# A change to a kernel

A Trainium2 kernel in Tile for eight cores. Each change is traced through the code before it is run; then its result is given, and at the end why.

## The inputs

From the reference program:

~~~python
kernel_name = 'mk_macaron_d1_jaxref_r8_b7d470'
_drawn_inputs = setup_float32
def setup_float32(seed: int=0):
    np.random.seed(seed)
    _w = jnp.asarray
    def _L0_attn_setup():
        import jax, jax.numpy as jnp
        import numpy as np
        B, T, C = (4, 512, 128)
        H = 16
        D = C // H
        W_SCALE = 0.02
        key = jax.random.key(0)
        ks = jax.random.split(key, 9)
        inp = {'x': jax.random.normal(ks[0], (B, T, C), dtype=jnp.float32)}
        for i, nm in enumerate(['q', 'k', 'v', 'o']):
            inp[f'W{nm}'] = jax.random.normal(ks[1 + i], (C, C), dtype=jnp.float32) * W_SCALE
            inp[f'b{nm}'] = jnp.zeros((C,), dtype=jnp.float32)
        return inp
    _L0_attn_in = _L0_attn_setup()
    def _L0_ffn_setup():
        import jax, jax.numpy as jnp
        import numpy as np
        E = 8
        K = 2
        CAP_FACTOR = 1.0
        key = jax.random.key(0)
        k0, k1, k2, k3 = jax.random.split(key, 4)
        B, S, M, H = (4, 256, 128, 512)
        x = jax.random.normal(k0, (B, S, M), jnp.float32)
        wg = jax.random.normal(k1, (M, E), jnp.float32) * 0.02
        w1 = jax.random.normal(k2, (E, M, H), jnp.float32) * 0.02
        b1 = jnp.zeros((E, H), jnp.float32)
        w2 = jax.random.normal(k3, (E, H, M), jnp.float32) * 0.02
        b2 = jnp.zeros((E, M), jnp.float32)
        return {'x': x, 'wg': wg, 'w1': w1, 'b1': b1, 'w2': w2, 'b2': b2}
    _L0_ffn_in = _L0_ffn_setup()
    _d = {'L0_attn_x': _L0_attn_in['x'], 'L0_attn_Wq': _L0_attn_in['Wq'], 'L0_attn_bq': _L0_attn_in['bq'], 'L0_attn_Wk': _L0_attn_in['Wk'], 'L0_attn_bk': _L0_attn_in['bk'], 'L0_attn_Wv': _L0_attn_in['Wv'], 'L0_attn_bv': _L0_attn_in['bv'], 'L0_attn_Wo': _L0_attn_in['Wo'], 'L0_attn_bo': _L0_attn_in['bo'], 'L0_ffn_wg': _L0_ffn_in['wg'], 'L0_ffn_w1': _L0_ffn_in['w1'], 'L0_ffn_b1': _L0_ffn_in['b1'], 'L0_ffn_w2': _L0_ffn_in['w2'], 'L0_ffn_b2': _L0_ffn_in['b2']}
    _x0 = _d['L0_attn_x']
    _d['L0_attn_x'] = jax.random.normal(jax.random.fold_in(jax.random.key(0), 1), (8, 512, 128), dtype=_x0.dtype)
    del _x0
    return _d
def setup_float32(seed=0):
    import zlib
    import numpy as np
    out = dict(_drawn_inputs(seed))
    spreads = {'L0_attn_bq': (0.0, 2.0),
     'L0_attn_bk': (0.0, 2.0),
     'L0_attn_bv': (0.0, 0.369),
     'L0_attn_bo': (0.0, 0.1),
     'L0_ffn_b1': (0.0, 0.381),
     'L0_ffn_b2': (0.0, 0.1)}
    factors = {'L0_attn_Wq': 37.826, 'L0_attn_Wk': 23.844, 'L0_attn_Wv': 8.0}
    for name, (base, spread) in spreads.items():
        noise = np.random.default_rng([zlib.crc32(name.encode()), seed]).standard_normal(out[name].shape)
        drawn = base * np.exp(spread * noise) if base else spread * noise
        out[name] = jnp.asarray(drawn.astype(out[name].dtype))
    for name, factor in factors.items():
        out[name] = (out[name] * factor).astype(out[name].dtype)
    return out
def setup_inputs():
    return {k: jnp.asarray(v).astype(jnp.bfloat16) for k, v in setup_float32(0).items()}
~~~

## The kernel

This version passes the check below.

~~~python
import ml_dtypes
import numpy as np
import concourse.bass as bass
from concourse import mybir
from concourse.kernels.custom_comms.mesh import tile_mesh_allgather_device
BF = mybir.dt.bfloat16
F32 = mybir.dt.float32
ALU = mybir.AluOpType
ACTF = mybir.ActivationFunctionType
AX = mybir.AxisListType
GROUPS = [list(range(8))]
CAP = 1024.0
def input_shard_spec():
    return {"L0_attn_x": (("core_a", "core_b", "hbm"), None, None)}
def bc(ap, axis, n):
    a = ap.unsqueeze(axis)
    shape = list(a.shape)
    shape[axis] = n
    return a.to_broadcast(shape)
def kernel(tc, ins, outs):
    nc = tc.nc
    x, out = ins["L0_attn_x"], outs[0]
    p = np.arange(128)
    ident = np.eye(128)
    lstr = (p[:, None] < p[None, :]).astype(np.float64)
    blk16 = ((p[:, None] // 8) == np.arange(16)[None, :]).astype(np.float64)
    bmask = ((p[:, None] // 8) == (p[None, :] // 8)).astype(np.float64)
    fold = np.eye(128)
    fold[127, :] = -1.0
    fold[:, 127] = 0.0
    ctab = nc.inline_tensor(
        np.concatenate([ident, fold, lstr, bmask, blk16], 1).astype(ml_dtypes.bfloat16), name="ctab"
    )
    lt = np.zeros((8, 8, 128), np.float32)
    for me in range(8):
        lt[me, :me, :] = 1.0
    ltab = nc.inline_tensor(lt.astype(ml_dtypes.bfloat16), name="ltab")
    with (
        tc.sbuf_pool(name="const", bufs=1) as cp,
        tc.sbuf_pool(name="work", bufs=1) as wp,
        tc.sbuf_pool(name="hp", bufs=6) as hp,
        tc.sbuf_pool(name="prp", bufs=4) as prp,
        tc.psum_pool(name="pu", bufs=4) as pu,
        tc.psum_pool(name="py", bufs=2) as py,
        tc.psum_pool(name="pm", bufs=2) as pm,
    ):
        x_bf = cp.tile([128, 4, 128], BF, name="x_bf")
        xr = x[:, :, :].rearrange("b (p j) c -> p (b j) c", p=128)
        ct = cp.tile([128, 528], BF, name="ct")
        wg = cp.tile([128, 8], BF, name="wg")
        w1r = cp.tile([128, 8, 512], BF, name="w1r")
        w1 = cp.tile([128, 8, 512], BF, name="w1")
        w2 = cp.tile([128, 8, 4, 128], BF, name="w2")
        wraw = cp.tile([128, 4, 128], BF, name="wraw")
        w1v = ins["L0_ffn_w1"][:, :, :].rearrange("e c h -> c e h")
        w2v = ins["L0_ffn_w2"][:, :, :].rearrange("e (p k) c -> p e k c", k=4)
        nc.sync.dma_start(out=x_bf[:, 0:2, :], in_=xr[:, 0:2, :])
        nc.scalar.dma_start(out=x_bf[:, 2:4, :], in_=xr[:, 2:4, :])
        nc.sync.dma_start(out=ct[:], in_=ctab[:, :])
        nc.scalar.dma_start(out=wg[:], in_=ins["L0_ffn_wg"][:, :])
        nc.scalar.preload_act_table_set("natural_log_exp_and_others")
        for e in (slice(0, 1), slice(1, 2), slice(2, 4), slice(4, 6), slice(6, 8)):
            nc.sync.dma_start(out=w1r[:, e, :], in_=w1v[:, e, :])
        idn, fld, lst, bm, b16 = ct[:, 0:128], ct[:, 128:256], ct[:, 256:384], ct[:, 384:512], ct[:, 512:528]
        pid = nc.gpsimd.partition_id()
        lme = cp.tile([8, 128], BF, name="lme")
        nc.gpsimd.dma_start(out=lme[:], in_=ltab[bass.ds(pid, 1), :, :].rearrange("o r p -> (o r) p"))
        b2s = cp.tile([8, 128], BF, name="b2s")
        nc.sync.dma_start(out=w1[127:128, :, :], in_=ins["L0_ffn_b1"][:, :].unsqueeze(0))
        nc.sync.dma_start(out=b2s[:], in_=ins["L0_ffn_b2"][:, :])
        nc.sync.dma_start(out=w2[:, 0:2, :, :], in_=w2v[:, 0:2, :, :])
        bkv = cp.tile([2, 256], BF, name="bkv")
        nc.gpsimd.memset(bkv[:, 0:128], 1.0)
        nc.gpsimd.memset(bkv[:, 128:256], 0.0)
        bq2 = cp.tile([2, 128], BF, name="bq2")
        nc.gpsimd.memset(bq2[:], 1.0)
        bo = cp.tile([1, 128], BF, name="bo")
        hold = cp.tile([1, 32], BF, name="hold")
        def late_loads(cnt):
            nc.sync.dma_start(out=hold[:], in_=cnt)
            nc.sync.dma_start(out=w2[:, 2:4, :, :], in_=w2v[:, 2:4, :, :])
            nc.sync.dma_start(out=w2[:, 4:8, :, :], in_=w2v[:, 4:8, :, :])
            for i, n in enumerate("qkvo"):
                nc.sync.dma_start(out=wraw[:, i, :], in_=ins["L0_attn_W" + n][:, :])
            nc.sync.dma_start(out=bkv[0:1, 0:128], in_=ins["L0_attn_bk"][:].unsqueeze(0))
            nc.sync.dma_start(out=bkv[0:1, 128:256], in_=ins["L0_attn_bv"][:].unsqueeze(0))
            nc.sync.dma_start(out=bq2[0:1, :], in_=ins["L0_attn_bq"][:].unsqueeze(0))
            nc.sync.dma_start(out=bo[:], in_=ins["L0_attn_bo"][:].unsqueeze(0))
        junk = cp.tile([128, 512], BF, name="junk")
        nc.vector.memset(junk[:], 1.0)
        one2 = cp.tile([2, 512], BF, name="one2")
        nc.vector.memset(one2[:], 1.0)
        onec = cp.tile([128, 1], BF, name="onec")
        nc.vector.memset(onec[:], 1.0)
        one8 = cp.tile([8, 128], BF, name="one8")
        nc.vector.memset(one8[:], 1.0)
        epsr = cp.tile([1, 8], BF, name="epsr")
        for e in range(8):
            nc.vector.memset(epsr[:, e : e + 1], -1e-7 * e)
        e127 = cp.tile([1, 128], BF, name="e127")
        nc.vector.memset(e127[:], 0.0)
        nc.vector.memset(e127[:, 127:128], 1.0)
        epst = cp.tile([128, 1], F32, name="epst")
        nc.vector.memset(epst[:], 1e-5)
        neg1 = cp.tile([128, 1], F32, name="neg1")
        nc.vector.memset(neg1[:], -1.0)
        H0, H1 = slice(0, 2), slice(2, 4)
        G3, Q2, Q3 = slice(0, 3), slice(2, 3), slice(3, 4)
        UNITS = [(js, e) for js in (H0, Q2, Q3) for e in range(8)]
        xnf = []
        for i in range(2):
            t = wp.tile([128, 4, 128], BF, name="xnf%d" % i)
            nc.gpsimd.memset(t[:, :, 127:128], 1.0)
            xnf.append(t)
        class Norm:
            def __init__(self, xin, xn, tg, ncol):
                self.xin, self.xn, self.tg, self.ncol = xin, xn, tg, ncol
                self.st = wp.tile([128, 4, 6], F32, name="st" + tg)
                self.mv = wp.tile([128, 4, 2], F32, name="mv" + tg)
                self.lg = wp.tile([128, 4], F32, name="lg" + tg)
                self.rs = wp.tile([128, 4], F32, name="rs" + tg)
                self.xt = wp.tile([128, 4, 128], BF, name="xt" + tg)
            def moments(self, js, src=None):
                for j in range(js.start, js.stop):
                    nc.vector.bn_stats(self.st[:, j, :], self.xin[:, j, :] if src is None else src[:, j - js.start, :])
            def scales(self, js):
                for j in range(js.start, js.stop):
                    nc.vector.bn_aggr(self.mv[:, j, :], self.st[:, j, :])
                nc.scalar.activation(self.lg[:, js], self.mv[:, js, 1], ACTF.Ln, bias=epst[:])
                nc.scalar.activation(self.rs[:, js], self.lg[:, js], ACTF.Exp, scale=-0.5)
            def stats(self, js, src=None):
                self.moments(js, src)
                self.scales(js)
            def normalise(self, js, src=None):
                for j in range(js.start, js.stop):
                    x_j = self.xin[:, j, 0 : self.ncol] if src is None else src[:, j - js.start, 0 : self.ncol]
                    nc.vector.tensor_scalar(
                        self.xn[:, j, 0 : self.ncol], x_j,
                        self.mv[:, j, 0:1], self.rs[:, j : j + 1], ALU.subtract, ALU.mult,
                    )
            def transpose(self, js, on_act=False):
                n = js.stop - js.start
                tp = pm.tile([128, n, 128], BF, name="tp", tag="m")
                for j in range(js.start, js.stop):
                    nc.tensor.transpose(tp[:, j - js.start, :], self.xn[:, j, :], idn)
                if on_act:
                    nc.scalar.activation(self.xt[:, js, :], tp[:], ACTF.Copy)
                else:
                    nc.vector.tensor_copy(self.xt[:, js, :], tp[:])
            def apply(self, js, on_act=False):
                self.normalise(js)
                self.transpose(js, on_act)
        class Ffn:
            def __init__(self, xin, nrm, tg, res, dve_relu):
                self.xin, self.xt, self.tg, self.res = xin, nrm.xt, tg, res
                self.w1k = w1[:].rearrange("c e (p k) -> c e k p", k=4)
                self.hs = {}
                self.first = []
                self.dve_relu = dve_relu
                self.ys = {}
                self.mx = wp.tile([128, 4, 8], F32, name="mx" + tg)
                self.acc = wp.tile([128, 4, 128], F32, name="acc" + tg)
                self.lps = None
            def logits(self, js):
                if self.lps is None:
                    self.lps = pm.tile([128, 4, 8], F32, name="lps" + self.tg, tag="m")
                for j in range(js.start, js.stop):
                    nc.tensor.matmul(self.lps[:, j, :], lhsT=self.xt[:, j, :], rhs=wgf[:, 0:8], start=True, stop=False)
                    nc.tensor.matmul(self.lps[:, j, :], lhsT=self.xt[:, j, :], rhs=wgf[:, 8:16], start=False, stop=True)
                for j in range(js.start, js.stop):
                    nc.vector.max(self.mx[:, j, :], self.lps[:, j, :])
            def counts(self):
                tg, mx = self.tg, self.mx
                M = wp.tile([128, 4, 2, 8], BF, name="M" + tg)
                self.M = M
                nc.vector.tensor_tensor(M[:], bc(self.lps[:], 2, 2), bc(mx[:, :, 0:2], 3, 8), ALU.is_equal)
                Mf = M[:].rearrange("p j k e -> p j (k e)")
                self.Mf = Mf
                cps = pm.tile([1, 2, 16], F32, name="cps", tag="m")
                for i in range(2):
                    nc.tensor.matmul(cps[:], lhsT=onec[:], rhs=Mf[:, 2 * i : 2 * i + 2, :], start=(i == 0), stop=(i == 1))
                cnt = wp.tile([1, 32], BF, name="cnt" + tg)
                nc.vector.tensor_copy(cnt[:], cps[:].rearrange("p i f -> p (i f)"))
                every = wp.tile([8, 32], BF, name="every" + tg)
                self.every, self.cnt = every, cnt
                with tc.collective(replica_groups=GROUPS, shared_outs=[every[:]], sems=1) as cc:
                    (recv,) = cc.sems
                    inc = cc.remote_dma_broadcast_einops(
                        every[:], cnt[:], remote_sem=recv, repeat="R p f -> S (R p) f"
                    )
                    cc.wait_inc(recv, inc, acquire=[every[:]])
            def ratio(self):
                tg, mx = self.tg, self.mx
                self.d = wp.tile([128, 4], F32, name="d" + tg)
                self.ex = wp.tile([128, 4], F32, name="ex" + tg)
                nc.vector.tensor_tensor(self.d[:], mx[:, :, 1], mx[:, :, 0], ALU.subtract)
                nc.scalar.activation(self.ex[:], self.d[:], ACTF.Exp)
            def weights(self):
                tg, d, ex = self.tg, self.d, self.ex
                g = wp.tile([128, 4, 2], F32, name="g" + tg)
                nc.vector.tensor_scalar(d[:], ex[:], 1.0, 2.0, ALU.add, ALU.mult)
                nc.vector.reciprocal(g[:, :, 0], d[:])
                nc.vector.tensor_tensor(g[:, :, 1], g[:, :, 0], ex[:], ALU.mult)
                self.MG = wp.tile([128, 4, 2, 8], F32, name="MG" + tg)
                nc.vector.tensor_tensor(self.MG[:], self.M[:], bc(g[:], 3, 8), ALU.mult)
            def positions(self):
                Mf = self.Mf
                self.pos = pm.tile([128, 4, 16], F32, name="pos", tag="m")
                for j in range(4):
                    nc.tensor.matmul(self.pos[:], lhsT=lst, rhs=bc(Mf[:, j, :], 1, 4), start=(j == 0), stop=False)
                for j in range(3):
                    nc.tensor.matmul(self.pos[:, j + 1 : 4, :], lhsT=idn, rhs=bc(Mf[:, j, :], 1, 3 - j), start=False, stop=False)
            def gates(self):
                tg, every, pos = self.tg, self.every, self.pos
                for i in range(2):
                    nc.tensor.matmul(pos[:], lhsT=lme[:], rhs=bc(every[:, 16 * i : 16 * i + 16], 1, 4), start=False, stop=False)
                    nc.tensor.matmul(
                        pos[:, :, 8:16], lhsT=one8[:], rhs=bc(every[:, 16 * i : 16 * i + 8], 1, 4), start=False, stop=(i == 1)
                    )
                V = wp.tile([128, 4, 16], F32, name="V" + tg)
                nc.vector.scalar_tensor_tensor(
                    V[:], pos[:], CAP, self.MG[:].rearrange("p j k e -> p j (k e)"), ALU.is_lt, ALU.mult
                )
                self.G = wp.tile([128, 4, 8], F32, name="G" + tg)
                nc.vector.tensor_tensor(self.G[:], V[:, :, 0:8], V[:, :, 8:16], ALU.add)
                self.Gb = wp.tile([128, 4, 8], BF, name="Gb" + tg)
                nc.vector.tensor_tensor(self.Gb[:], V[:, :, 0:8], V[:, :, 8:16], ALU.add)
            def bias2a(self):
                gtp = pm.tile([8, 4, 128], F32, name="gtp", tag="m")
                for j in range(4):
                    nc.tensor.matmul(gtp[:, j, :], lhsT=self.Gb[:, j, :], rhs=idn, start=True, stop=True)
                self.gt = wp.tile([8, 4, 128], BF, name="gt" + self.tg)
                nc.scalar.activation(self.gt[:], gtp[:], ACTF.Copy)
            def bias2b(self):
                bps = pm.tile([128, 4, 128], F32, name="bps", tag="m")
                for j in range(4):
                    nc.tensor.matmul(bps[:, j, :], lhsT=self.gt[:, j, :], rhs=b2s[:], start=True, stop=True)
                nc.vector.tensor_tensor(self.acc[:], bps[:], self.xin[:], ALU.add)
            def up(self, u):
                js, e = UNITS[u]
                n = js.stop - js.start
                h = hp.tile([128, 4, 128 * n], BF, name="h", tag="h")
                self.hs[u] = h
                rhs = self.xt[:, js, :].rearrange("c j t -> c (j t)")
                kk = 4 // n
                for a in range(n):
                    ps = pu.tile([128, kk, 128 * n], F32, name="ups", tag="u")
                    for k in range(kk):
                        nc.tensor.matmul(ps[:, k, :], lhsT=self.w1k[:, e, kk * a + k, :], rhs=rhs, start=True, stop=True)
                    if a == n - 1 and u in self.dve_relu:
                        nc.vector.tensor_scalar(h[:, kk * a : kk * a + kk, :], ps[:], 0.0, None, ALU.max)
                    else:
                        nc.scalar.activation(h[:, kk * a : kk * a + kk, :], ps[:], ACTF.Relu)
            def down(self, u):
                js, e = UNITS[u]
                n = js.stop - js.start
                y = py.tile([128, n, 128], F32, name="y", tag="y")
                self.ys[u] = y
                for j in range(n):
                    for k in range(4):
                        nc.tensor.matmul(
                            y[:, j, :], lhsT=self.hs[u][:, k, 128 * j : 128 * j + 128], rhs=w2[:, e, k, :],
                            start=(k == 0), stop=(k == 3),
                        )
            def combine(self, u):
                js, e = UNITS[u]
                n = js.stop - js.start
                y = self.ys[u]
                if n == 1 or e >= 6:
                    for i in range(n):
                        j = js.start + i
                        nc.vector.scalar_tensor_tensor(
                            (self.res if e == 7 else self.acc)[:, j, :], y[:, i, :], self.G[:, j, e : e + 1],
                            self.acc[:, j, :], ALU.mult, ALU.add,
                        )
                else:
                    pr = prp.tile([128, n, 128], F32, name="pr", tag="pr")
                    nc.vector.tensor_tensor(pr[:], y[:], bc(self.G[:, js, e], 2, 128), ALU.mult)
                    if u <= 1:
                        self.first.append(pr)
                    else:
                        self.gather(js, pr)
            def gather(self, js, pr):
                nc.gpsimd.tensor_tensor(self.acc[:, js, :], self.acc[:, js, :], pr[:], ALU.add)
            def run(self, n0, hook):
                self.weights()
                self.positions()
                done = 0
                def lower(upto):
                    nonlocal done
                    while done < 24 and done <= upto:
                        self.down(done)
                        if done == 2:
                            self.bias2b()
                            for pr in self.first:
                                self.gather(H0, pr)
                        self.combine(done)
                        hook("down", done)
                        if done == 0:
                            self.bias2a()
                        done += 1
                for u in range(n0, 24):
                    self.up(u)
                    hook("up", u)
                    if u == n0:
                        self.gates()
                    else:
                        lower(min(u - 2 if u < 10 else u - 3, done + 1))
                hook("last", 23)
                lower(23)
        ENG = {mybir.EngineType.SP, mybir.EngineType.PE, mybir.EngineType.Activation, mybir.EngineType.DVE}
        with tc.manual_schedule(engines=ENG):
            def keep_warm(n):
                warm = py.tile([128, 512], F32, name="warm", tag="y")
                for i in range(n):
                    nc.tensor.matmul(warm[:], lhsT=junk[:, 0:128], rhs=junk[:], start=True, stop=True)
            def tick_over(n):
                warm = py.tile([128, 512], F32, name="warm", tag="y")
                for i in range(n):
                    nc.tensor.matmul(warm[:, 0:128], lhsT=junk[:, 0:128], rhs=junk[:, 0:128], start=True, stop=True)
            keep_warm(6)
            n1 = Norm(x_bf, xnf[0], "1", 127)
            n1.stats(H0)
            n1.stats(H1)
            wgp = pm.tile([128, 8], F32, name="wgp", tag="m")
            nc.tensor.matmul(wgp[:], lhsT=e127[:], rhs=epsr[:], start=True, stop=False)
            nc.tensor.matmul(wgp[:], lhsT=fld, rhs=wg[:], start=False, stop=True)
            tick_over(4)
            wgf = cp.tile([128, 16], BF, name="wgf")
            x1 = wp.tile([128, 4, 128], F32, name="x1")
            f1 = Ffn(x_bf, n1, "1", x1, ())
            def fold_w1(e, on_act):
                wps = pm.tile([128, 512], F32, name="wps", tag="m")
                nc.tensor.matmul(wps[:], lhsT=fld, rhs=w1r[:, e, :], start=True, stop=True)
                if on_act:
                    nc.scalar.activation(w1[0:127, e, :], wps[0:127, :], ACTF.Copy)
                else:
                    nc.vector.tensor_copy(w1[0:127, e, :], wps[0:127, :])
            n1.normalise(H0)
            n1.normalise(H1)
            nc.vector.tensor_copy(wgf[:, 0:8], wgp[:])
            nc.vector.tensor_tensor(wgf[:, 8:16], wgp[:], wgf[:, 0:8], ALU.subtract)
            n1.transpose(H0, True)
            tick_over(3)
            fold_w1(0, True)
            n1.transpose(H1)
            tick_over(4)
            f1.logits(H0)
            fold_w1(1, True)
            f1.logits(H1)
            f1.ratio()
            f1.up(0)
            f1.counts()
            late_loads(f1.cnt[:])
            fold_w1(2, False)
            tick_over(4)
            def fold_rest(u):
                if u <= 5:
                    fold_w1(u + 2, False)
            xn2 = wp.tile([128, 4, 128], BF, name="xn2")
            n2 = Norm(x1, xn2, "2", 128)
            xt2 = n2.xt
            fq = wp.tile([128, 512], BF, name="fq")
            eq = wp.tile([128, 512], F32, name="eq")
            rq = wp.tile([128, 512], F32, name="rq")
            fk = wp.tile([128, 4, 128], BF, name="fk")
            ek = wp.tile([128, 4, 128], F32, name="ek")
            rk = wp.tile([128, 4, 128], F32, name="rk")
            vv = wp.tile([128, 4, 144], BF, name="vv")
            nc.gpsimd.memset(vv[:, :, 128:144], 1.0)
            wt = cp.tile([128, 4, 128], BF, name="wt")
            def prep_attn():
                wps = pm.tile([128, 4, 128], BF, name="wtp", tag="m")
                for i in range(4):
                    nc.tensor.transpose(wps[:, i, :], wraw[:, i, :], idn)
                nc.scalar.activation(wt[:], wps[:], ACTF.Copy)
            kq = {}
            def project(js, pools):
                n = js.stop - js.start
                kp, vp, qp = (p.tile([128, n, 128], F32, name="kvq", tag=t) for p, t in pools)
                for i in range(n):
                    nc.tensor.matmul(kp[:, i, :], lhsT=one2[:, 0:128], rhs=bkv[:, 0:128], start=(i == 0), stop=False)
                    nc.tensor.matmul(vp[:, i, :], lhsT=one2[:, 0:128], rhs=bkv[:, 128:256], start=(i == 0), stop=False)
                nc.tensor.matmul(qp[:], lhsT=bq2[:], rhs=one2[:, 0 : 128 * n], start=True, stop=False)
                kq[js.start] = kp, vp, qp[:].rearrange("c j t -> c (j t)")
            def project2(js):
                kp, vp, qp = kq[js.start]
                for w, y in ((1, kp), (2, vp)):
                    for j in range(js.start, js.stop):
                        nc.tensor.matmul(
                            y[:, j - js.start, :], lhsT=xt2[:, j, :], rhs=wt[:, w, :], start=False, stop=(j == js.stop - 1)
                        )
                nc.tensor.matmul(qp, lhsT=wt[:, 0, :], rhs=xt2[:, js, :].rearrange("c j t -> c (j t)"), start=False, stop=True)
            def phi_k1(js):
                kp, vp, qp = kq[js.start]
                nc.vector.tensor_scalar(rk[:, js, :], kp[:], 1.0, None, ALU.min)
                nc.scalar.activation(ek[:, js, :], rk[:, js, :], ACTF.Exp, bias=neg1[:])
            def phi_k2(js):
                nc.vector.tensor_tensor(fk[:, js, :], ek[:, js, :], kq[js.start][0][:], ALU.max)
            def copy_v(js):
                nc.scalar.activation(vv[:, js, 0:128], kq[js.start][1][:], ACTF.Copy)
            def phi_q1(js):
                qp = kq[js.start][2]
                ts = slice(128 * js.start, 128 * js.stop)
                nc.scalar.activation(rq[:, ts], qp, ACTF.Relu, bias=1.0, scale=-1.0)
            def phi_qe(js):
                ts = slice(128 * js.start, 128 * js.stop)
                nc.scalar.activation(eq[:, ts], rq[:, ts], ACTF.Exp, scale=-1.0)
            def phi_q2(js):
                ts = slice(128 * js.start, 128 * js.stop)
                nc.vector.tensor_tensor(fq[:, ts], eq[:, ts], kq[js.start][2], ALU.max)
            spun = {}
            def spin(n):
                if "t" not in spun:
                    spun["t"] = pm.tile([128, 512], F32, name="spun", tag="m")
                for i in range(n):
                    nc.tensor.matmul(spun["t"][:, 0:128], lhsT=junk[:, 0:128], rhs=junk[:, 0:128], start=True, stop=True)
            x1h = wp.tile([128, 4, 128], BF, name="x1h")
            x1l = wp.tile([128, 4, 128], BF, name="x1l")
            def split(js):
                nc.gpsimd.tensor_copy(x1h[:, js, :], x1[:, js, :])
                nc.gpsimd.tensor_tensor(x1l[:, js, :], x1[:, js, :], x1h[:, js, :], ALU.subtract)
            def hook1(what, u):
                if what == "up":
                    if u <= 5:
                        fold_w1(u + 2, False)
                    if u == 8:
                        prep_attn()
                    if u == 11:
                        n2.normalise(H0)
                    if u == 13:
                        n2.transpose(H0)
                    if u == 20:
                        n2.normalise(Q2)
                    if u == 22:
                        n2.transpose(Q2)
                elif what == "down":
                    if u == 7:
                        n2.stats(H0)
                    if u == 15:
                        n2.stats(Q2)
                    if u == 22:
                        phi_k1(G3)
                        copy_v(G3)
                        phi_q1(G3)
                        split(G3)
                else:
                    project(G3, ((pu, "u"), (pu, "u"), (pu, "u")))
                    project2(G3)
            aps = {}
            def out_bias(js):
                aps[js.start] = py.tile([128, 2, 128], F32, name="aps", tag="y")
                y = aps[js.start][:]
                nc.tensor.matmul(y, lhsT=idn, rhs=x1h[:, js, :], start=True, stop=False)
                nc.tensor.matmul(y, lhsT=idn, rhs=x1l[:, js, :], start=False, stop=False)
                for i in range(2):
                    nc.tensor.matmul(y[:, i, :], lhsT=one2[0:1, 0:128], rhs=bo[:], start=False, stop=False)
            f1.run(1, hook1)
            n2.stats(Q3)
            phi_k2(G3)
            phi_qe(G3)
            spin(14)
            out_bias(H0)
            n2.normalise(Q3)
            phi_q2(G3)
            project(Q3, ((pu, "u"), (pu, "u"), (pu, "u")))
            n2.transpose(Q3, True)
            split(Q3)
            spin(5)
            project2(Q3)
            phi_k1(Q3)
            copy_v(Q3)
            phi_k2(Q3)
            phi_q1(Q3)
            phi_qe(Q3)
            out_bias(H1)
            spin(6)
            kv = pm.tile([128, 144], F32, name="kv", tag="m")
            for j in range(4):
                nc.tensor.matmul(kv[:], lhsT=fk[:, j, :], rhs=vv[:, j, :], start=(j == 0), stop=(j == 3))
            kvm = wp.tile([128, 144], BF, name="kvm")
            nc.vector.tensor_tensor(kvm[:], kv[:], ct[:, 384:528], ALU.mult)
            phi_q2(Q3)
            spin(4)
            o = wp.tile([128, 4, 128], BF, name="o")
            den = wp.tile([128, 4, 16], F32, name="den")
            rden = wp.tile([128, 4, 16], F32, name="rden")
            ot = wp.tile([128, 4, 128], BF, name="ot")
            x2 = wp.tile([128, 4, 128], F32, name="x2")
            n3 = Norm(x2, xnf[1], "3", 127)
            x3 = wp.tile([128, 4, 128], BF, name="x3")
            f2 = Ffn(x2, n3, "3", x3, ())
            nps = {}
            def numden(js):
                nps[js.start] = pu.tile([128, 2, 144], F32, name="nps", tag="u")
                for i in range(2):
                    j = js.start + i
                    nc.tensor.matmul(
                        nps[js.start][:, i, :], lhsT=fq[:, 128 * j : 128 * j + 128], rhs=kvm[:],
                        start=True, stop=True,
                    )
            def divide(js):
                np_ = nps[js.start]
                nc.vector.tensor_scalar(den[:, js, :], np_[:, :, 128:144], 1e-6, None, ALU.max)
                nc.vector.reciprocal(rden[:, js, :], den[:, js, :])
                nc.vector.tensor_tensor(
                    o[:, js, :].rearrange("p j (h e) -> p j h e", h=16),
                    np_[:, :, 0:128].rearrange("p j (h e) -> p j h e", h=16),
                    bc(rden[:, js, :], 3, 8),
                    ALU.mult,
                )
            def turn(js):
                otp = pm.tile([128, 2, 128], BF, name="otp", tag="m")
                for i in range(2):
                    nc.tensor.transpose(otp[:, i, :], o[:, js.start + i, :], idn)
                nc.scalar.activation(ot[:, js, :], otp[:], ACTF.Copy)
            def out_proj(js):
                for i in range(2):
                    nc.tensor.matmul(
                        aps[js.start][:, i, :], lhsT=ot[:, js.start + i, :], rhs=wt[:, 3, :], start=False, stop=(i == 1)
                    )
            def norm3(js):
                n3.normalise(js, aps[js.start])
                nc.scalar.activation(x2[:, js, :], aps[js.start][:], ACTF.Copy)
            numden(H0)
            numden(H1)
            divide(H0)
            spin(8)
            turn(H0)
            divide(H1)
            spin(5)
            out_proj(H0)
            n3.stats(H0, aps[0])
            turn(H1)
            spin(4)
            out_proj(H1)
            n3.moments(H1, aps[2])
            norm3(H0)
            n3.scales(H1)
            spin(12)
            n3.transpose(H0, True)
            norm3(H1)
            spin(5)
            f2.logits(H0)
            f2.up(0)
            f2.up(1)
            n3.transpose(H1)
            f2.logits(H1)
            f2.ratio()
            f2.up(2)
            f2.counts()
            spun.clear()
            ov = out[:, :, :].rearrange("r (p j) c -> p r j c", p=128)
            def send(js):
                n = js.stop - js.start
                got = cp.tile([128, 8, 128 * n], BF, name="got%d" % js.start)
                tile_mesh_allgather_device(
                    tc, got[:], x3[:, js, :].rearrange("p j c -> p (j c)"), "R p f -> S p R f", replica_groups=GROUPS
                )
                nc.sync.dma_start(out=ov[:, :, js, :], in_=got[:].rearrange("p r (j c) -> p r j c", j=n))
            def hook2(what, u):
                if what == "down" and u == 7:
                    send(H0)
                if what == "down" and u == 15:
                    send(Q2)
            f2.run(3, hook2)
            send(Q3)
~~~

## The check

Each version is built for the chip and then run in the instruction-level simulator with its race detector on. The run must end, and the outputs must be finite and agree with the reference within bounds. A version can fail by a data race, a semaphore race, a deadlock, NaN or inf, wrong values, a read of memory that it has not written, or a refusal by the build. The simulator fills memory that was never written with NaN and refuses most reads of bytes that still belong to an earlier tile. Tile gives a tile its slot at its first write; tiles of one tag take their slots in the order in which the code first writes them, while other ready work may be reordered; a deadlock over slots is found when the kernel is built. The race detector takes semaphore waits and drains, with what follows from them, as order. Queue order serves between TensorE's matmuls and transposes, except in the row-tile case below; on another engine it does not order a compute instruction's write after an earlier compute instruction's read, whatever the distance. It also counts as data races, when nothing orders them, two engines on one PSUM bank and 32-partition quadrant, reads included; two matmuls from different row tiles of one tiling mode into one bank and quadrant; and two Pool instructions in which different Q7 cores both read or both write the same 16 partitions, the cores being counted from each operand's start partition. A wait on an engine's compute instruction covers its earlier compute instructions. Most reads of SBUF or PSUM bytes last written under another tensor's name are refused, padding included.

## Change 1, to the kernel above

~~~diff
--- before.py
+++ after.py
@@ -305,7 +305,7 @@
                     if u == n0:
                         self.gates()
                     else:
-                        lower(min(u - 2 if u < 10 else u - 3, done + 1))
+                        lower(min(u - 2 if u < 9 or u > 21 else u - 3, done + 1))
                 hook("last", 23)
                 lower(23)
         ENG = {mybir.EngineType.SP, mybir.EngineType.PE, mybir.EngineType.Activation, mybir.EngineType.DVE}
@@ -394,18 +394,18 @@
             def phi_k1(js):
                 kp, vp, qp = kq[js.start]
                 nc.vector.tensor_scalar(rk[:, js, :], kp[:], 1.0, None, ALU.min)
+            def phi_ke(js):
                 nc.scalar.activation(ek[:, js, :], rk[:, js, :], ACTF.Exp, bias=neg1[:])
             def phi_k2(js):
                 nc.vector.tensor_tensor(fk[:, js, :], ek[:, js, :], kq[js.start][0][:], ALU.max)
             def copy_v(js):
                 nc.scalar.activation(vv[:, js, 0:128], kq[js.start][1][:], ACTF.Copy)
             def phi_q1(js):
-                qp = kq[js.start][2]
                 ts = slice(128 * js.start, 128 * js.stop)
-                nc.scalar.activation(rq[:, ts], qp, ACTF.Relu, bias=1.0, scale=-1.0)
+                nc.vector.tensor_scalar(rq[:, ts], kq[js.start][2], 1.0, None, ALU.min)
             def phi_qe(js):
                 ts = slice(128 * js.start, 128 * js.stop)
-                nc.scalar.activation(eq[:, ts], rq[:, ts], ACTF.Exp, scale=-1.0)
+                nc.scalar.activation(eq[:, ts], rq[:, ts], ACTF.Exp, bias=neg1[:])
             def phi_q2(js):
                 ts = slice(128 * js.start, 128 * js.stop)
                 nc.vector.tensor_tensor(fq[:, ts], eq[:, ts], kq[js.start][2], ALU.max)
@@ -426,27 +426,27 @@
                         fold_w1(u + 2, False)
                     if u == 8:
                         prep_attn()
-                    if u == 11:
+                    if u == 10:
+                        n2.scales(H0)
+                    if u == 12:
                         n2.normalise(H0)
-                    if u == 13:
+                    if u == 14:
                         n2.transpose(H0)
-                    if u == 20:
+                    if u == 19:
+                        n2.scales(Q2)
+                    if u == 21:
                         n2.normalise(Q2)
-                    if u == 22:
+                    if u == 23:
                         n2.transpose(Q2)
                 elif what == "down":
                     if u == 7:
-                        n2.stats(H0)
+                        n2.moments(H0)
+                        split(H0)
                     if u == 15:
-                        n2.stats(Q2)
-                    if u == 22:
-                        phi_k1(G3)
-                        copy_v(G3)
-                        phi_q1(G3)
-                        split(G3)
+                        n2.moments(Q2)
+                        split(Q2)
                 else:
                     project(G3, ((pu, "u"), (pu, "u"), (pu, "u")))
-                    project2(G3)
             aps = {}
             def out_bias(js):
                 aps[js.start] = py.tile([128, 2, 128], F32, name="aps", tag="y")
@@ -456,20 +456,27 @@
                 for i in range(2):
                     nc.tensor.matmul(y[:, i, :], lhsT=one2[0:1, 0:128], rhs=bo[:], start=False, stop=False)
             f1.run(1, hook1)
-            n2.stats(Q3)
-            phi_k2(G3)
-            phi_qe(G3)
-            spin(14)
+            n2.moments(Q3)
+            project2(G3)
+            n2.scales(Q3)
+            phi_k1(G3)
+            phi_ke(G3)
+            spin(10)
             out_bias(H0)
             n2.normalise(Q3)
-            phi_q2(G3)
-            project(Q3, ((pu, "u"), (pu, "u"), (pu, "u")))
             n2.transpose(Q3, True)
             split(Q3)
-            spin(5)
+            phi_q1(G3)
+            phi_qe(G3)
+            phi_k2(G3)
+            copy_v(G3)
+            project(Q3, ((pm, "m"), (pu, "u"), (pu, "u")))
+            spin(2)
             project2(Q3)
             phi_k1(Q3)
+            phi_ke(Q3)
             copy_v(Q3)
+            phi_q2(G3)
             phi_k2(Q3)
             phi_q1(Q3)
             phi_qe(Q3)
@@ -519,8 +526,7 @@
                     nc.tensor.matmul(
                         aps[js.start][:, i, :], lhsT=ot[:, js.start + i, :], rhs=wt[:, 3, :], start=False, stop=(i == 1)
                     )
-            def norm3(js):
-                n3.normalise(js, aps[js.start])
+            def keep_x2(js):
                 nc.scalar.activation(x2[:, js, :], aps[js.start][:], ACTF.Copy)
             numden(H0)
             numden(H1)
@@ -530,25 +536,27 @@
             divide(H1)
             spin(5)
             out_proj(H0)
+            turn(H1)
             n3.stats(H0, aps[0])
-            turn(H1)
             spin(4)
             out_proj(H1)
             n3.moments(H1, aps[2])
-            norm3(H0)
+            n3.normalise(H0, aps[0])
+            spin(10)
+            n3.transpose(H0, True)
             n3.scales(H1)
-            spin(12)
-            n3.transpose(H0, True)
-            norm3(H1)
-            spin(5)
+            spin(4)
             f2.logits(H0)
             f2.up(0)
+            n3.normalise(H1, aps[2])
             f2.up(1)
             n3.transpose(H1)
             f2.logits(H1)
             f2.ratio()
             f2.up(2)
             f2.counts()
+            keep_x2(H0)
+            keep_x2(H1)
             spun.clear()
             ov = out[:, :, :].rearrange("r (p j) c -> p r j c", p=128)
             def send(js):
~~~

### Trace

1. The diff, hunk by hunk.
- `lower(min(u - 2 if u < 9 or u > 21 else u - 3, done + 1))`: alters when each `down`, `combine` and "down" hook is traced, in both FFNs. It touches the order of py tag "y" tiles.
- `phi_k1` loses its Exp to the new `phi_ke` (rk, ek).
- `phi_q1` moves from ScalarE to VectorE and writes min(q, 1) to rq. `phi_qe` takes `bias=neg1[:]`.
- `hook1`: stats are split into `moments` on "down" 7 and 15 and `scales` on "up" 10 and 19. Normalise and transpose shift to 12, 14, 21 and 23. `split` goes per part, and `project2(G3)` leaves "last". It touches n2's st, mv, lg, rs.
- After `f1.run`: the phi order changes, and the Q3 kp moves to pm tag "m".
- `norm3` becomes `keep_x2`, placed after `f2.counts()`. Normalise is called directly, and H1's is later.

2. The pipeline loop comes first. In `run` each trip is `self.up(u)`, then `hook("up", u)`, then either `self.gates()` or `lower(...)`. The "up" hook therefore precedes that trip's `lower`. For f1, n0 = 1.
- u = 1: gates, done = 0.
- u = 2: min(0, 1) = 0, so down 0 is traced and done = 1.
- u = 3: min(1, 2) = 1, so down 1 is traced and done = 2.
- The same pattern holds to u = 8: min(6, 7) = 6, so down 6 is traced and done = 7.
- u = 9: 9 is not below 9, so u - 3 = 6. The argument is min(6, 8) = 6 and done = 7 exceeds it, so nothing is lowered.
- u = 10: min(7, 8) = 7, so down 7 is traced, but only after `hook("up", 10)`.
- u = 18: down 15. u = 21: down 18, done = 19.
- u = 22: min(20, 20) = 20, so downs 19 and 20. u = 23: down 21. The final `lower(23)` gives 22 and 23.
Under the old line u = 9 gave u - 2 = 7, so down 7 fell in trip 9.

3. Does `n2.scales(H0)` find its statistics? The new hook has `if u == 10: n2.scales(H0)` under "up", and `if u == 7: n2.moments(H0)` under "down". By step 2, both fall in trip 10, with the "up" hook first. `scales` runs `nc.vector.bn_aggr(self.mv[:, j, :], self.st[:, j, :])` for j = 0, 1.

The only writer of n2's st is `bn_stats(self.st[:, j, :], ...)` in `moments`. The tile `st2` comes from `wp.tile([128, 4, 6], F32, name="st" + tg)` with tg "2", has no memset, and is touched by no earlier call, since `Norm(x1, xn2, "2", 128)` only allocates. The first access to `st2` in the code is thus a read.

VectorE is in ENG, so its instructions follow the code's order. Dependencies derive from access history, and a later write cannot become the producer of an earlier read; at best it is held behind that read. The aggregation therefore takes bytes never written. This is independent of timing.

4. Could another call fill `st2` first? `n2.moments(Q2)` comes at trip 18 and `n2.moments(Q3)` after `f1.run`, and both write other columns. `n1` and `n3` have their own st tiles under tags "1" and "3". Nothing covers columns 0:2 before trip 10.

5. The Q2 pair asks the same question. Down 15 is traced in trip 18 by step 2, and `n2.scales(Q2)` waits for "up" 19. The order is right there, and `normalise(Q2)` at 21 and `transpose(Q2)` at 23 follow. The mistake lies in H0 alone, at the threshold of 9.

6. The phi arithmetic: the old eq was exp(-relu(1 - q)) = exp(min(q, 1) - 1). The new one is exp(rq - 1) with rq = min(q, 1), which is equal. The new `tensor_scalar` has one PSUM input and an fp32 SBUF output, legal for VectorE. `neg1` is memset to -1.0 before use.

7. `split(H0)` at "down" 7 follows `self.combine(done)`, whose e == 7 case writes `self.res`, namely x1[:, 0:2]. `split(Q2)` follows unit 15 in the same way, and `split(Q3)` stays after `f1.run`. Each part is split before the `out_bias` call that reads it.

8. PSUM slots after `f1.run`. G3 holds three pu slots. `phi_k2(G3)` and `copy_v(G3)` end kp and vp before `project(Q3, ...)`, so only the G3 qp is live and two of the three free slots suffice.

In pm, `spun` holds one of two slots. The Q3 `tp` is copied out before kp takes the other, and `phi_k2(Q3)` ends kp before `kv` is written. `numden` comes after `phi_q2` for both parts, so its two pu tiles find room. No cycle appears.

9. The f2 head: `n3.scales(H1)` follows `n3.moments(H1, aps[2])`, and `n3.normalise(H1, aps[2])` follows that. Both `keep_x2` calls precede `f2.run`, where `bias2b` reads x2 and the first `down` needs a "y" slot, so the two `aps` tiles are released in time. Between ScalarE and VectorE reads of `aps[2]`, the Trainium skill says same-bank reads by two engines collide; the two fall in one tile, whose accesses Tile serialises.

10. Weighing: one fault was found, and it holds on every schedule. `bn_aggr` reads `st2` columns 0:2 in trip 10 before `bn_stats` writes them. The forecast is a refusal as a read of never-written memory. NaN reaching rs, or a complaint from the builder over a tile read before its first write, is the less likely way for it to surface first.

Verdict before the run: it reads memory that it has not written, or goes out of bounds (chance of passing: 3 in 100).

### Result

The version read memory that it had not written, or went out of bounds.

~~~text
concourse.bass_interp.WorkerFailure: Worker process crashed during simulation: 1 (exit code 1), 2 (exit code 1), 3 (exit code 1), 4 (exit code 1), 5 (exit code 1), 6 (exit code 1), 7 (exit code 1), 8 (exit code 1)
Worker 1 raised RuntimeError: Attempt to read data for sbuf tensor st2_301 (id: 45) accessed memory that's uninitialized
(The other workers' errors are in this exception's `raised`, and on stderr.)
~~~

## Trying a fix

Step 3 already found this fault: `st2_301` in the message is `n2`'s statistics tile, read by `n2.scales(H0)` on "up" 10 before down 7 of the same trip. The repair moves `scales(H0)` to "up" 11, keeping the new threshold of 9.

~~~diff
--- before.py
+++ after.py
@@ -427,5 +427,5 @@
                     if u == 8:
                         prep_attn()
-                    if u == 10:
+                    if u == 11:
                         n2.scales(H0)
                     if u == 12:
~~~

`moments(H0)` is traced at the end of trip 10, so `bn_aggr` on "up" 11 follows both writes, and `normalise(H0)` on "up" 12 still follows `scales`. Q2 keeps 18, 19, 21. No tile or slot is added. At most five `h` tiles of six are live, and the `pm`, `pu` and `py` slots after `f1.run` free up in code order. The remaining risk is a fault in the reordered attention tail that the early read hid. Chance of passing: 90 in 100.

The patched version passed the check.

The pass confirms that `scales(H0)` on "up" 11 comes after its statistics are written, and the reordered tail, run here for the first time, raised no second fault; the patched version was not run on a chip. The patch cures the fault and keeps the rest of the change. It gives up one trip of the distance between the scales and `normalise(H0)` on "up" 12. Restoring `u < 10` would also have mended the order.

## Why change 1 failed

The deciding rule is that a tile must be written before it is read; the check's own terms state it. Before the change, `n2.stats(H0)` ran moments and scales together inside the "down" 7 hook, so no shift of the threshold in `lower` could part them.

A chip would be harmed too (not run): the code makes the aggregation take whatever bytes lie in SBUF, so the first two token columns would be normalised with stray statistics.

The trace in hindsight. The forecast before the first run was right. Step 3 decided it, using the trip counts of step 2, and both hold, as does step 4.

Step 1 says too much when it has the new `lower` line alter when each `down` is traced: against the old line only downs 7, 20 and 21 move, to trips 10, 22 and 23. The order of the "y" tiles does not change either, since the downs keep their sequence and both `out_bias` calls still come after the last of them.

Step 10 left open a builder complaint or NaN as the first sign. The result settles this: the build ended, all eight workers crashed in simulation, and worker 1, whose error is printed, stopped on the read. The patched version keeps the Q2 timing, the slots and the phi order of steps 5 to 9, and its pass agrees with them in the simulator.

To carry over. When a change splits a producer and its consumer across two hooks of a software pipeline, or shifts the lag between them, run the loop by hand around the threshold, and check which hook of that trip is traced first.
